# A change to a kernel

A Trainium2 kernel in raw Bass. Each change is traced through the code before it is run; then its result is given, and at the end why.

## The inputs

From the reference program:

~~~python
kernel_name = 'mk_flamingo_gated_d4_seqx_r8_1a2d3a'
~~~

The reference program's inputs, by name, type and shape:

~~~text
x: float32 [128, 64, 128]
ctx_768: float32 [128, 64, 96]
mask_BxS2_bk0: bool [128, 64]
mask_BxS2_bf1: bool [128, 64]
g_xattn: float32 [4]
g_ffn: float32 [4]
L0_xattn_W_q: float32 [128, 512]
L0_xattn_W_k: float32 [96, 512]
L0_xattn_W_v: float32 [96, 512]
L0_xattn_W_o: float32 [512, 128]
L0_xattn_b_o: float32 [128]
L0_ffn_sim_matrix: float32 [128, 16]
L0_ffn_gates: float32 [16]
L0_ffn_q_proj: float32 [16, 128, 64]
L0_ffn_k_proj: float32 [16, 128, 64]
L0_ffn_v_proj: float32 [16, 128, 64]
L0_ffn_o_proj: float32 [16, 64, 128]
L1_xattn_Wq: float32 [128, 512]
L1_xattn_Wk: float32 [96, 512]
L1_xattn_Wv: float32 [96, 512]
L1_xattn_Wo: float32 [512, 128]
L1_xattn_bo: float32 [128]
L1_ffn_w_freq_real: float32 [128, 128]
L1_ffn_w_freq_imag: float32 [128, 128]
L1_ffn_bias: float32 [128]
L2_xattn_Wq: float32 [128, 128]
L2_xattn_bq: float32 [128]
L2_xattn_Wk: float32 [96, 128]
L2_xattn_bk: float32 [128]
L2_xattn_Wv: float32 [96, 128]
L2_xattn_bv: float32 [128]
L2_xattn_Wo: float32 [128, 128]
L2_xattn_bo: float32 [128]
L2_ffn_gate_w: float32 [32, 128]
L2_ffn_gate_bias: float32 [32]
L2_ffn_expert_gate: float32 [32, 64, 128]
L2_ffn_expert_up: float32 [32, 64, 128]
L2_ffn_expert_down: float32 [32, 128, 64]
L2_ffn_shared_gate: float32 [128, 128]
L2_ffn_shared_up: float32 [128, 128]
L2_ffn_shared_down: float32 [128, 128]
L3_xattn_g_norm: float32 [128]
L3_xattn_null_kv: float32 [2, 64]
L3_xattn_Wq: float32 [128, 1024]
L3_xattn_Wkv: float32 [96, 2048]
L3_xattn_Wout: float32 [1024, 128]
L3_xattn_g_out: float32 [128]
L3_ffn_U1: float32 [128, 32]
L3_ffn_V1: float32 [32, 512]
L3_ffn_b1: float32 [512]
L3_ffn_U2: float32 [512, 32]
L3_ffn_V2: float32 [32, 128]
L3_ffn_b2: float32 [128]
~~~

## The kernel

This version passes the check below. Parts that the changes do not touch are left out, as marked.

~~~python
import concourse.bass as bass
from concourse import mybir
from contextlib import ExitStack
import numpy as np
FP = mybir.dt.float32
FR = mybir.dt.float32r
U8 = mybir.dt.uint8
ALU = mybir.AluOpType
ACT = mybir.ActivationFunctionType
AX = mybir.AxisListType
P = 128
S = 64
D = 128
DC = 96
TG = 4
GT = TG * P
HP = 8
DH = 64
# ... lines 19 to 29 left out
class Chip:
    def __init__(self, nc, ctx):
        self.nc, self.ctx, self.own, self.w = nc, ctx, [], {}
    def sbuf(self, name, shape, dt=FP):
        return self.ctx.enter_context(self.nc.sbuf_tensor(name, shape, dt))
# ... lines 35 to 46 left out
    def carve(self, area=None):
        at = [0]
        area = self.work if area is None else area
        def take(shape):
            n = int(np.prod(shape))
# ... lines 52 to 59 left out
        return take
def setup(c, d):
    nc = c.nc
    V, A, T, G = nc.vector, nc.scalar, nc.tensor, nc.gpsimd
    def res(name, shape, dt=FP):
        t = c.sbuf(name, shape, dt)
        c.w[name] = t
        return t
    ntile = c.ntile
    res("x", [P, ntile, D])
    res("ident", [P, P])
    res("tg", [P, 8])
    early = c.early = res("early", [P, 8 * 4 * D + NE0 * QKV + NE0 * DH // P * D])
    at = [0]
    def place(name, shape, parts=P):
        n = int(np.prod(shape))
        t = early[0:parts, at[0]:at[0] + n]
        c.w[name] = t if len(shape) == 1 else t.rearrange("p (a b) -> p a b", b=shape[-1])
        at[0] += n
    for n in ("l0", "l1"):
        place(n + "_wq", [4 * D]), place(n + "_wk", [4 * D], DC), place(n + "_wv", [4 * D], DC), place(n + "_wo", [4, D])
    place("l0f_w", [NE0 * QKV]), place("l0f_o", [NE0 * DH // P, D])
    at[0] = 0
    place("l2f_g", [W2N]), place("l2f_u", [W2N]), place("l2f_d", [W2N // P, D])
    res("l3_wq", [P, 8 * D])
    res("l3_wk", [DC, 8 * D])
    res("l3_wv", [DC + 1, 8 * D])
    res("l3_wo", [P, 8, D])
    res("l2_wq", [P, D]), res("l2_wk", [DC, D]), res("l2_wve", [DC, 2, DH]), res("l2_wo", [P, D])
    for n in ("l2_wq", "l2_wk", "l2_wo"):
        c.w[n] = c.w[n][:, :]
    c.w["l2_wve"] = c.w["l2_wve"][:, :, :]
    for n in ("l3_wq", "l3_wk", "l3_wv"):
        c.w[n] = c.w[n][:, :]
    c.w["l3_wo"] = c.w["l3_wo"][:, :, :]
    res("l2_bcol", [P, 3])
    res("rows", [P, 6, D])
    res("hm4", [P, 4])
    res("nkcol", [P, 1])
    res("nvcol", [P, 1])
# ... lines 100 to 106 stand in the diff
    res("l0f_sim", [P, NE0])
    res("dup", [P, P])
    res("l0f_sig", [P, NE0])
    res("causal", [P, P])
    res("iota16", [P, NE0])
    res("l2f_wr", [P, NE2])
    res("l2f_bias", [P, NE2])
    res("tri4", [P, 4, 4])
    res("ones", [P, P])
    res("simsq", [P, NE0]), res("simn2", [P, NE0])
    c.boot = Boot(c, d)
class Boot:
    def __init__(self, c, d):
        self.c, self.d = c, d
        self.xv = d["x"].rearrange("(n p) c -> p n c", p=P)
        sem = lambda n: c.sem("boot_" + n)
        self.wk, self.wq, self.wv, self.wo, self.x0, self.x1, self.x2, self.xr, self.ctx, self.ctx1 = (
            sem(n) for n in ("wk", "wq", "wv", "wo", "x0", "x1", "x2", "xr", "ctx", "ctx1"))
        self.ident, self.tg, self.gates, self.rows, self.null, self.rest = (sem(n) for n in ("ident", "tg", "gates", "rows", "null", "rest"))
        self.consts, self.squares, self.simn, self.clipped, self.power, self.tanh, self.exp, self.sig, self.rows_ready = (
            sem(n) for n in ("consts", "squares", "simn", "clipped", "power", "tanh", "exp", "sig", "rows_ready"))
        w = c.w
        self.nulls = [(w["l3_wo"], d["l3_wo"]), (w["nvcol"][:, :], d["nvcol"]), (w["gncol"][:, :], d["gncol"]),
                      (w["l3_wq"], d["l3_wq"]), (w["nkcol"][:, :], d["nkcol"])]
        self.others = [(w[n], d[n]) for n in ("l0f_w", "l0f_o")]
        self.others += [(w["dup"][:, :], d["dup"]), (w["causal"][:, :], d["causal"]), (w["iota16"][:, :], d["iota16"])]
        self.others += [(w[n], d[n]) for n in ("l1_wq", "l1_wk", "l1_wv", "l1_wo")]
        self.others += [(w[n], d[n]) for n in ("l2_wq", "l2_wk", "l2_wve", "l2_wo", "l3_wk", "l3_wv")]
        self.others += [(w["hm4"][:, :], d["hm4"]), (w["l2_bcol"][:, :], d["l2_bcol"]), (w["l3f_b1"][:, :], d["l3f_b1"]),
                        (w["l3f_u1"][:, :], d["l3f_u1"]), (w["l3f_v1"][:, :], d["l3f_v1"]),
                        (w["l3f_u2"][:, :, :], d["l3f_u2"]), (w["l3f_v2"][:, :], d["l3f_v2"]),
                        (w["l2f_wr"][:, :], d["l2f_wr"]), (w["l2f_bias"][:, :], d["l2f_bias"]), (w["tri4"][:, :, :], d["tri4"])]
    def rows_of(self, lo, hi):
        return self.c.w["x"][:, lo:hi, :], self.xv[:, lo:hi, :]
    def sync_first(self, sp):
        c, d = self.c, self.d
        sp.dma_start(*self.rows_of(0, TG)).then_inc(self.x0, 16)
        sp.dma_start(c.ctx01[0:DC, 0, :], d["ctxT"][:, 0:GT]).then_inc(self.ctx, 16)
        sp.dma_start(c.w["ident"][:, :], d["ident"]).then_inc(self.ident, 16)
        sp.dma_start(*self.rows_of(TG, 2 * TG)).then_inc(self.x1, 16)
        sp.dma_start(c.ctx01[0:DC, 1, :], d["ctxT"][:, GT:2 * GT]).then_inc(self.ctx1, 16)
    def sync_second(self, sp):
        c, d, n = self.c, self.d, self.c.ntile
        sp.dma_start(c.w["rows"][:, :, :], d["rows"]).then_inc(self.rows, 16)
# ... lines 151 to 163 left out
        c, d, A = self.c, self.d, self.c.nc.scalar
# ... lines 165 to 167 left out
        c, A = self.c, self.c.nc.scalar
# ... lines 169 to 184 left out
        c, T = self.c, self.c.nc.tensor
# ... lines 186 to 192 left out
    def vector_rows(self, ve):
        c, V = self.c, self.c.nc.vector
        ve.wait_ge(self.rows, 16)
        ve.wait_ge(self.tanh, 1)
        for row, gate in ((0, 0), (1, 1), (2, 5), (3, 2), (4, 7), (5, 3)):
            last = V.tensor_scalar(c.w["rows"][:, row, :], c.w["rows"][:, row, :], c.w["tg"][:, gate:gate + 1], None, ALU.mult)
# ... lines 199 to 213 left out
class Norm:
# ... lines 215 to 261 left out
    def bias(self, pool, g):
        c, G = self.c, self.c.nc.gpsimd
        pool.wait_ge(self.ready, g + 1)
        G.tensor_tensor(self.xg(g), self.xg(g), bc(c.w["rows"][:, self.bias_row, :], 1, TG), ALU.add).then_inc(self.biased, 1)
    def pool(self, pool, g):
        for r in range(self.n):
            self.rstd(pool, g, r)
        if self.bias_row is not None:
            self.bias(pool, g)
# ... lines 271 to 301 left out
def split_low(c, low, x, high):
    return c.nc.vector.tensor_tensor(low, x, high.bitcast(FP), ALU.subtract)
def product3(c, out, lhs, rhs):
    (lh, ll), (rh, rl) = lhs, rhs
    T = c.nc.tensor
    T.matmul(out, lh, rh, start=True, stop=False)
    T.matmul(out, lh, rl, start=False, stop=False)
    return T.matmul(out, ll, rh, start=False, stop=True)
# ... lines 310 to 317 left out
def need(eng, sem, v):
    if not isinstance(v, int) or v > 0:
        eng.wait_ge(sem, v)
# ... lines 321 to 334 left out
def wide_attention(c, d, layer, boot=None):
    nc = c.nc
    V, A, T, G = nc.vector, nc.scalar, nc.tensor, nc.gpsimd
# ... lines 338 to 349 left out
    hn, hT = c.hn, w([GT])
    cs = w([GT])
    keys_area = c.carve(c.early) if null else w
    kT, qT = [w([NJ, 2 * TG * SW]) for _ in range(2)], [keys_area([NJ, GT]) for _ in range(2)]
# ... lines 354 to 360 left out
    ch, cl = [r([GT]) for _ in range(2)], [r([GT]) for _ in range(2)]
    vh, vl = [r([TG, 3, S]) for _ in range(2)], [r([TG, 3, S]) for _ in range(2)]
    nhq = 1 if null else 2
    hh, hl = [r([GT]) for _ in range(nhq)], [r([GT]) for _ in range(nhq)]
# ... lines 365 to 368 left out
    if null:
        y = w([TG, D])
        fst, fmv, frstd = w([TG, 6]), w([TG, 2]), w([TG])
    jobs = [c.ps[:, 0, :], c.ps[:, 1, :]]
    ps_s = c.ps[:, 2:4, :].rearrange("p s (j k) -> p (s j) k", k=P)[:, :, 0:SW]
    ps_t = c.ps[:, 4, :].rearrange("p (j q) -> p j q", q=P)
    value_bank = lambda t: c.ps[:, 0 if t == 1 else 4, :]
    ps_o = c.ps[:, 5:7, 0:NJ * S].rearrange("p b (j q) -> p b j q", q=S)
    acc = c.ps[:, 7, :].rearrange("p (t c) -> p t c", c=D)
# ... lines 378 to 381 left out
    ht_full, ht_out, hq_high, hq_low, high, low = (sem(n) for n in ("ht_full", "ht_out", "hq_high", "hq_low", "high", "low"))
    v_full, v_done, k_full, k_done, q_full, q_done = (sem(n) for n in ("v_full", "v_done", "k_full", "k_done", "q_full", "q_done"))
    s_ready, s_read, max_ready, sub_ready, exp_ready = (sem(n) for n in ("s", "s_read", "max", "sub", "exp"))
    sum_ready, rec_ready, p_ready, pt_ready, pt_out = (sem(n) for n in ("sum", "rec", "p", "pt", "pt_out"))
# ... lines 386 to 409 left out
    with nc.Block() as block:
        @block.sync
        def _(sp):
            def load(dst, s, un):
                sp.dma_start(dst[0:DC, :], d["ctxT"][:, bass.ds(un.g * GT, GT)]).then_inc(s, 16)
# ... lines 415 to 421 left out
            def body(it, last):
                for u in range(2):
                    un = Unit(it, u, passes)
                    if not (u == 1 and isinstance(it, int) and it == units // 2 - 2):
                        sp.wait_ge(low, un.k + 3)
# ... lines 427 to 438 left out
        def _(pool):
            def split(un, raw=cs):
                if raw is cs:
                    pool.wait_ge(cs_in, (un.k - 1) * 16)
                G.tensor_tensor(ch[un.u][0:DC, :], raw[0:DC, :], c.zero[0:DC, 0:GT], ALU.add).then_inc(high, 1)
                pool.wait_ge(high, un.k + 1)
                G.tensor_tensor(cl[un.u][0:DC, :], raw[0:DC, :], ch[un.u][0:DC, :].bitcast(FP), ALU.subtract).then_inc(low, 1)
            def split_rows(g, i):
                pool.wait_ge(hq_high, g + 1)
                G.tensor_tensor(hl[i], hT, hh[i].bitcast(FP), ALU.subtract).then_inc(hq_low, 1)
            def spread(un, part):
                pool.wait_ge((high, low)[part], un.k + 1)
# ... lines 451 to 455 left out
            def scale_probs(n, un, t):
                pool.wait_ge(rec_ready, n + 1)
                G.tensor_tensor(pn[t % 2], pr[t % 2][:, :, 0:S], bc(rec[t % 2], 2, S), ALU.mult).then_inc(p_ready, 1)
# ... lines 459 to 463 left out
            def add(g):
                pool.wait_ge(fin_y, g + 1)
                G.tensor_tensor(y, y, bc(c.w["rows"][:, 5, :], 1, TG), ALU.mult).then_inc(fin_yg, 1)
# ... lines 467 to 484 left out
            def body(it, last):
                for u in range(2):
                    for t in range(TG):
# ... lines 488 to 519 left out
                        if t == 2 and not null and not prior and u == 0:
                            if boot:
                                pool.wait_ge(boot.rows_ready, 1)
                            norm.bias(pool, 0), norm.bias(pool, 1)
                        if t == 2 and not null and not last:
                            norm.bias(pool, un.k + 2)
# ... lines 526 to 533 left out
        def _(te):
# ... lines 535 to 555 left out
            def scores(n, un, t):
                need(te, sub_ready, n)
                te.sem_inc(scores_begun, 1)
                for j in range(NJ):
                    for b in range(2):
                        for e in range(2):
                            rows, cols = slice(e * DH, e * DH + DH), slice(t * P + b * S, t * P + b * S + S)
                            keys = slice((2 * t + b) * SW, (2 * t + b + 1) * SW)
                            last = T.matmul(ps_s[b * S:b * S + S, (e ^ b) * NJ + j, :], qT[un.u][rows, j, cols], kT[un.u][rows, j, keys],
                                            start=True, stop=True)
                last.then_inc(s_ready, 1)
            def attend(t):
                te.sem_inc(attend_begun, 1)
                for j in range(NJ):
                    for b in range(2):
                        for s in range(2):
                            e = s ^ b
                            rows = slice(s * S, s * S + S)
                            last = T.matmul(ps_o[e * DH:e * DH + DH, b, j, :], vp[t % 2][rows, e, j, :], ptT[rows, j, b * S:b * S + S],
                                            start=True, stop=True)
                last.then_inc(o_ready, 1)
            def project(n, un, t):
                te.wait_ge(ot_out, n + 1)
                if t == 0 and un.p == 0:
                    need(te, acc_out if null else added, un.g)
# ... lines 581 to 586 left out
            te.wait_ge(low, 1)
# ... lines 588 to 606 left out
            te.wait_ge(low, 2)
# ... lines 608 to 624 left out
            def step(it, u, t, last):
                un, n = Unit(it, u, passes), it * 8 + (4 * u + t)
                end = last and u == 1
                te.wait_ge(p_ready, n + 1)
                need(te, pt_out, n)
# ... lines 630 to 646 left out
                if t < 2 or not end:
# ... lines 648 to 650 left out
                    if boot and isinstance(it, int) and it == 0 and u == 0 and t == 3:
                        te.wait_ge(sub_ready, n + 2)
                        boot.tensor(te, c.ps[:, 3, S:S + NE0])
# ... lines 654 to 660 left out
                if has_target(u, t, last):
# ... lines 662 to 666 left out
                    if t == 2:
                        te.wait_ge(low, target.k + 1)
# ... lines 669 to 679 left out
        def _(act):
            def take_key(un, j, bank):
                act.wait_ge(k_full, un.k * 4 + j + 1)
                A.activation(kT[un.u][:, j, :].rearrange("p (c k) -> p c k", k=SW)[:, :, 0:S], jobs[bank].rearrange("p (c k) -> p c k", k=S),
                             ACT.Copy).then_inc(k_done, 1)
            def take_query(un, j, bank):
                act.wait_ge(q_full, un.k * 4 + j + 1)
                A.activation(qT[un.u][:, j, :], jobs[bank], ACT.Copy).then_inc(q_done, 1)
            def take_values(n, t, src):
                act.wait_ge(v_full, n + 1)
                A.activation(vp[t % 2].rearrange("p e j c -> p (e j c)"), src, ACT.Copy).then_inc(v_done, 1)
            def take_hT(g):
                act.wait_ge(ht_full, g + 1)
                need(act, hq_low, g)
                A.activation(hT, c.ps[:, 4, :], ACT.Copy).then_inc(ht_out, 1)
            def rows_high(g, i):
                act.wait_ge(ht_out, g + 1)
                A.activation(hh[i], hT, ACT.Copy).then_inc(hq_high, 1)
# ... lines 698 to 700 left out
            def mask_rows(un):
                tiles = mask[:, bass.ds(un.g * TG, TG), :]
                A.activation(nm[un.u][:, :, 0:S], tiles, ACT.Copy, bias=NEG, scale=-NEG).then_inc(nm_ready, 1)
            def weights_high(dst, src, parts):
                for p in range(passes):
                    cols = slice(p * HP * DH, (p + 1) * HP * DH)
                    A.activation(dst[0:parts, cols], src[:, cols], ACT.Copy).then_inc(w_high, 1)
# ... lines 708 to 713 left out
            A.activation(ch[0][0:DC, :], c.ctx01[0:DC, 0, :], ACT.Copy).then_inc(high, 1)
# ... lines 715 to 720 left out
            if null:
                for i in range(2):
                    last_row = slice(DC, DC + 1)
                    ones = bc(c.w["ones"][last_row, :], 1, TG * 3 * S // P)
                    A.activation(vh[i][last_row, :, :, :].rearrange("c t b k -> c (t b k)").rearrange("c (n k) -> c n k", k=P), ones, ACT.Copy,
                                 scale=-1.0)
                    A.activation(vl[i][last_row, :, :, :].rearrange("c t b k -> c (t b k)").rearrange("c (n k) -> c n k", k=P), ones, ACT.Copy,
                                 scale=0.0)
                    A.activation(kT[i].rearrange("p j (c k) -> p j c k", k=SW)[:, :, :, S],
                                 bc(c.w["nkcol"][:, 0:1].broadcast_to((P, 2 * TG)), 1, NJ), ACT.Copy)
                    A.activation(nm[i][:, :, S], c.zero[:, 0:TG], ACT.Copy).then_inc(edges, 1)
# ... lines 732 to 736 left out
            A.activation(ch[1][0:DC, :], c.ctx01[0:DC, 0 if null else 1, :], ACT.Copy).then_inc(high, 1)
# ... lines 738 to 751 left out
            def body(it, last):
                for u in range(2):
                    for t in range(TG):
# ... lines 755 to 757 left out
                        A.activation(ptT.rearrange("p j q -> p (j q)"), c.ps[:, 4, :], ACT.Copy).then_inc(pt_out, 1)
# ... lines 759 to 763 left out
                        if null:
                            A.activation(oT.rearrange("p j b q -> p b j q"), ps_o, ACT.Identity, bias=c.w["nvcol"][:, 0:1]).then_inc(ot_out, 1)
                        else:
                            A.activation(oT.rearrange("p j b q -> p b j q"), ps_o, ACT.Copy).then_inc(ot_out, 1)
                        if masked and t == 0 and not end:
                            need(act, s_read, n)
# ... lines 770 to 778 left out
                        if null and t == 0 and u == 0 and not (isinstance(it, int) and it == 0):
                            act.wait_ge(acc_ready, un.g)
                            need(act, added, un.g - 1)
                            A.activation(y.rearrange("p t c -> p (t c)"), c.ps[:, 7, :], ACT.Copy).then_inc(acc_out, 1)
# ... lines 783 to 788 left out
            if null:
                act.wait_ge(acc_ready, c.ngroup)
                act.wait_ge(added, c.ngroup - 1)
                A.activation(y.rearrange("p t c -> p (t c)"), c.ps[:, 7, :], ACT.Copy).then_inc(acc_out, 1)
        @block.vector
        def _(ve):
            def shift(n, un, t):
# ... lines 796 to 798 left out
                need(ve, exp_ready, n - 1)
# ... lines 800 to 808 left out
            def sums(n, t):
                ve.wait_ge(exp_ready, n + 1)
                need(ve, p_ready, n - 1)
# ... lines 812 to 835 left out
            def weights_low(i, dst, high_part, src, parts):
                for p in range(passes):
                    cols = slice(p * HP * DH, (p + 1) * HP * DH)
                    ve.wait_ge(w_high, i * passes + p + 1)
                    V.tensor_tensor(dst[0:parts, cols], src[:, cols], high_part[0:parts, cols].bitcast(FP), ALU.subtract).then_inc(w_low, 1)
            def context_low(un):
                ve.wait_ge(high, un.k + 1)
                V.tensor_tensor(cl[un.u][0:DC, :], c.ctx01[0:DC, 0 if null else un.k, :], ch[un.u][0:DC, :].bitcast(FP),
                                ALU.subtract).then_inc(low, 1)
# ... lines 845 to 869 left out
            def body(it, last):
                for u in range(2):
                    for t in range(TG):
# ... lines 873 to 887 left out
                        if t < 2 or not end:
                            if boot and isinstance(it, int) and it == 0 and u == 0 and t == 3:
                                ve.wait_ge(s_ready, n + 3)
                                boot.vector_second(ve, c.ps[:, 3, S:S + NE0])
# ... lines 892 to 930 left out
def narrow_attention(c, d):
    nc = c.nc
    V, A, T, G = nc.vector, nc.scalar, nc.tensor, nc.gpsimd
# ... lines 934 to 939 left out
    hn, hT = c.hn, w([GT])
    ctx = [w([GT]) for _ in range(2)]
    qT = [w([GT]) for _ in range(2)]
    kz = [w([4, GT]) for _ in range(2)]
# ... lines 944 to 946 left out
    kst = w([GT])
# ... lines 948 to 950 left out
    ps_t, ps_j = c.ps[:, 0, :].rearrange("p (j q) -> p j q", q=P), c.ps[:, 1, :]
    ps_s = c.ps[:, 2:6, :].rearrange("p r (m k) -> p (r m) k", k=P)[:, :, 0:S]
    ps_o, ps_ot = c.ps[:, 6, 0:NH * W9].rearrange("p (h i) -> p h i", i=W9), c.ps[:, 6, 256:256 + P]
    acc = c.ps[:, 7, :].rearrange("p (t c) -> p t c", c=D)
# ... lines 955 to 972 left out
    with nc.Block() as block:
        @block.sync
        def _(sp):
            def load(un):
                sp.dma_start(ctx[un.u][0:DC, :], d["ctxT"][:, bass.ds(un.k * GT, GT)]).then_inc(ctx_in[un.u], 16)
# ... lines 978 to 993 left out
        def _(pool):
            def scale_rows(g):
# ... lines 996 to 998 left out
                G.tensor_tensor(hn, norm.xg(g), bc(c.mv[:, :, 0], 2, D), ALU.subtract).then_inc(centred, 1)
                pool.wait_ge(centred, g - 1)
                G.tensor_tensor(hn, hn, bc(c.rstd[:, 0:TG], 2, D), ALU.mult).then_inc(norm.ready, 1)
            def add_bias(g):
                pool.wait_ge(norm.ready, g + 1)
                pool.sem_inc(bias_begun, 1)
                G.tensor_tensor(norm.xg(g), norm.xg(g), bc(c.w["rows"][:, 3, :], 1, TG), ALU.add).then_inc(norm.biased, 1)
# ... lines 1006 to 1010 left out
            norm.bias(pool, 0), norm.rstd(pool, 1)
            clamp_above(0, 0)
            norm.bias(pool, 1)
# ... lines 1014 to 1029 left out
        def _(te):
# ... lines 1031 to 1036 left out
            def queries(un):
                T.matmul(ps_j, wq, hT, start=True, stop=True).then_inc(q_full, 1)
# ... lines 1039 to 1048 left out
            def scores(n, un, t):
                need(te, sub_ready, n)
                for b in range(2):
                    cols = slice(t * P + b * S, t * P + b * S + S)
                    for r in range(4):
                        rows = slice(32 * r, 32 * r + 32)
                        last = T.matmul(ps_s[b * S:b * S + S, 4 * r:4 * r + 4, :], qT[un.u][rows, cols], kz[un.u][rows, :, cols],
                                        start=True, stop=True)
                last.then_inc(s_ready, 1)
            def turn_probs(n, t, half):
                te.wait_ge(exp_ready, n + 1)
                need(te, pt_out, 2 * n + half)
# ... lines 1061 to 1067 left out
            def project(n, un, t):
                te.wait_ge(ot_out, n + 1)
                if t == 0:
                    need(te, added, un.k)
# ... lines 1072 to 1074 left out
            def weigh(n, un, t):
                te.wait_ge(pt_out, 2 * n + 2)
                need(te, ot_out, n)
                te.wait_ge(v_out, un.k * 2 + 2)
                for j in range(NJ):
                    for b in range(2):
                        half = slice(b * S, b * S + S)
# ... lines 1082 to 1086 left out
            T.matmul(c.ps[:, 6, 0:D], bvb, wo, start=True, stop=True).then_inc(row_full, 1)
# ... lines 1088 to 1142 left out
        def _(act):
            def take_turned(un):
                act.wait_ge(ht_full, un.k + 1)
                A.activation(hT, ps_j, ACT.Copy).then_inc(ht_out, 1)
            def take_queries(un):
                act.wait_ge(q_full, un.k + 1)
                A.activation(qT[un.u], ps_j, ACT.Identity, bias=c.w["l2_bcol"][:, 0:1]).then_inc(q_out, 1)
            def take_first_keys(un):
                act.wait_ge(k_full, un.k + 1)
                for m in range(4):
                    last = A.activation(kz[un.u][:, m, :], ps_j, ACT.Identity, bias=bk4[:, m:m + 1], scale=c.w["hm4"][:, m:m + 1])
                last.then_inc(k_out, 1)
            def take_keys(un):
                act.wait_ge(k_full, un.k + 1)
                need(act, kz_in, (un.k - 2) * SPREAD)
                A.activation(kst, ps_j, ACT.Identity, bias=c.w["l2_bcol"][:, 1:2]).then_inc(k_out, 1)
            def take_values(un, e):
                rows = slice(e * S, e * S + S)
                act.wait_ge(v_full, un.k + 1)
                A.activation(vz[un.u][rows, :, :, e, 0:HD], ps_j[rows, :].rearrange("p (s j d) -> p s j d", s=2 * TG, d=HD),
                             ACT.Copy).then_inc(v_out, 1)
            def take_probs(n, t, half):
                act.wait_ge(pt_ready, 2 * n + half + 1)
                A.activation(ptT[t % 2][:, 4 * half:4 * half + 4, :].rearrange("p j q -> p (j q)"), c.ps[:, 0, :], ACT.Copy).then_inc(pt_out, 1)
            def take_out(n, t):
                act.wait_ge(ot_ready, n + 1)
                A.activation(oT[t % 2], ps_ot, ACT.Copy).then_inc(ot_out, 1)
# ... lines 1170 to 1202 left out
        def _(ve):
            def shift(n, t):
                ve.wait_ge(s_ready, n + 1)
                need(ve, exp_ready, n - 1)
# ... lines 1207 to 1212 left out
            def normalise(n, t):
                ve.wait_ge(pv_ready, n + 1)
                need(ve, ot_ready, n - 1)
# ... lines 1216 to 1226 left out
            for u in range(2):
                for e in range(2):
                    for rows in range(2):
                        lo = HD if e == rows else 0
                        last = V.memset(vz[u][rows * S:rows * S + S, :, :, e, lo:W9], float(e == rows))
            last.then_inc(ones_in, 1)
            ve.wait_ge(row_full, 1)
            V.scalar_tensor_tensor(out=c.w["rows"][:, 3, :], in0=c.ps[:, 6, 0:D], scalar=c.w["tg"][:, 2:3], in1=c.w["rows"][:, 3, :],
# ... lines 1235 to 1267 left out
def spectral(c, d):
    nc = c.nc
    V, A, T, G = nc.vector, nc.scalar, nc.tensor, nc.gpsimd
    n = c.ngroup
    w = c.carve()
    xT = [w([GT]) for _ in range(2)]
    gc, mean = w([D]), w([P])
    st, mv, rstd = [w([TG, 6]) for _ in range(2)], [w([TG, 2]) for _ in range(2)], [w([TG]) for _ in range(2)]
    ps_t, acc, ps_g = [c.ps[:, i, :] for i in range(2)], [c.ps[:, 2 + i, :] for i in range(2)], c.ps[:, 4, 0:D]
# ... lines 1277 to 1282 left out
    with nc.Block() as block:
        @block.gpsimd
        def _(pool):
            def deviation(g):
                r = rstd[g % 2]
                pool.wait_ge(moments, g + 1)
                need(pool, added, g - 1)
# ... lines 1290 to 1294 left out
            def bias(g):
                pool.wait_ge(added, g + 1)
                G.tensor_tensor(xg(g), xg(g), bc(c.w["rows"][:, 2, :], 1, TG), ALU.add).then_inc(biased, 1)
            G.memset(mean, 1.0 / D).then_inc(mean_in, 1)
            deviation(0), deviation(1)
            for g in range(n):
                if g + 2 < n:
                    deviation(g + 2)
                bias(g)
# ... lines 1304 to 1306 left out
        def _(te):
            def turn(g):
                need(te, t_out, g - 1)
# ... lines 1310 to 1317 left out
            for g in range(n):
                te.wait_ge(t_out, g + 1)
                need(te, added, g - 1)
                for t in range(TG):
                    last = T.matmul(acc[g % 2][:, t * D:(t + 1) * D], xT[g % 2][:, t * P:(t + 1) * P], gc, start=True, stop=True)
# ... lines 1323 to 1325 left out
        @block.scalar
        def _(act):
            for g in range(n):
                act.wait_ge(t_ready, g + 1)
                need(act, y_ready, g - 1)
                A.activation(xT[g % 2], ps_t[g % 2], ACT.Copy).then_inc(t_out, 1)
        @block.vector
        def _(ve):
            def take_moments(g):
                need(ve, scale_ready, g - 1)
                for t in range(TG):
                    last = V.bn_stats(st[g % 2][:, t, :], c.w["x"][:, g * TG + t, :])
                last.then_inc(bn, 1)
                ve.wait_ge(bn, g + 1)
                V.memset(c.pause[:, 0:1], 0.0)
                for t in range(TG):
                    last = V.bn_aggr(mv[g % 2][:, t, :], st[g % 2][:, t, :])
                last.then_inc(moments, 1)
            take_moments(0)
            ve.wait_ge(gc_full, 1)
            V.tensor_tensor(gc, c.w["l1f_g"][:, :], ps_g, ALU.subtract).then_inc(gc_in, 1)
            take_moments(1)
            for g in range(n):
                if g + 2 < n:
                    take_moments(g + 2)
                if g == n - 2:
                    ve.wait_ge(biased, 1)
                    nxt.take_moments(ve)
                ve.wait_ge(y_ready, g + 1)
                ve.wait_ge(scale_ready, g + 1)
                for t in range(TG):
                    x = c.w["x"][:, g * TG + t, :]
                    last = V.scalar_tensor_tensor(out=x, in0=acc[g % 2][:, t * D:(t + 1) * D], scalar=rstd[g % 2][:, t:t + 1], in1=x,
                                                  op0=ALU.mult, op1=ALU.add)
                last.then_inc(added, 1)
                if g == n - 2:
                    nxt.scale(ve)
def low_rank(c, d):
    nc = c.nc
    V, A, T, G = nc.vector, nc.scalar, nc.tensor, nc.gpsimd
# ... lines 1366 to 1376 stand in the diff
    t_ready, t_out, p_ready, p_out, h_ready, h_out, q_ready, q_out, y_ready, added, stored = (
        sem(s) for s in ("t", "t_out", "p", "p_out", "h", "h_out", "q", "q_out", "y", "added", "stored"))
    def xg(g):
        return c.w["x"][:, g * TG:(g + 1) * TG, :]
    with nc.Block() as block:
        @block.sync
        def _(sp):
            out = d["out"].rearrange("(n p) c -> p n c", p=P)
            for g in range(n):
                sp.wait_ge(added, g + 1)
                sp.dma_start(out[:, g * TG:(g + 1) * TG, :], xg(g)).then_inc(stored, 16)
            sp.wait_ge(stored, 16 * n)
        @block.gpsimd
        def _(pool):
            def deviation(g):
                r = rstd[g % 2]
                pool.wait_ge(moments, g + 1)
                G.tensor_tensor(r, mv[g % 2][:, :, 1], c.w["eps"][:, 0:TG], ALU.add).then_inc(eps_added, 1)
                pool.wait_ge(eps_added, g + 1)
                G.tensor_tensor(r, r, c.w["half"][:, 0:TG], ALU.pow).then_inc(scale_ready, 1)
            def bias(g):
                pool.wait_ge(ready, g + 1)
                G.tensor_tensor(xg(g), xg(g), bc(c.w["rows"][:, 4, :], 1, TG), ALU.add).then_inc(biased, 1)
            for g in range(n):
                if g + 1 < n:
                    deviation(g + 1)
                bias(g)
        @block.tensor
        def _(te):
            def turn(g):
                te.wait_ge(ready, g + 1)
                need(te, t_out, g)
                for t in range(TG):
                    last = T.transpose(ps_t[:, t * P:(t + 1) * P], hn[g % 2][:, t, :], c.w["ident"][:, :])
                last.then_inc(t_ready, 1)
# ... lines 1412 to 1425 stand in the diff
                for j in range(4):
                    last = T.matmul(ps_q[j * R:(j + 1) * R, :], u2[:, j, :], hid[:, j, :], start=True, stop=True)
                last.then_inc(q_ready, 1)
            def finish(g):
                te.wait_ge(q_out, g + 1)
                need(te, added, g)
                for t in range(TG):
                    last = T.matmul(acc[:, t * D:(t + 1) * D], up[:, t * P:(t + 1) * P], v2[:, :], start=True, stop=True)
                last.then_inc(y_ready, 1)
            for i in range(-4, n):
                if 0 <= i:
                    finish(i)
                if 0 <= i + 1 < n:
                    lower_again(i + 1)
                if 0 <= i + 2 < n:
                    widen(i + 2)
                if 0 <= i + 3 < n:
                    lower(i + 3)
                if i + 4 < n:
                    turn(i + 4)
        @block.scalar
        def _(act):
            def take_hT(g):
                act.wait_ge(t_ready, g + 1)
                need(act, p_ready, g)
# ... lines 1451 to 1463 stand in the diff
                        gelu(i + 2, j)
                if 0 <= i + 3 < n:
                    take_low(i + 3)
                if i + 4 < n:
                    take_hT(i + 4)
        @block.vector
        def _(ve):
            def take_moments(g):
                need(ve, scale_ready, g - 1)
                for t in range(TG):
                    last = V.bn_stats(st[g % 2][:, t, :], c.w["x"][:, g * TG + t, :])
                last.then_inc(bn, 1)
                ve.wait_ge(bn, g + 1)
                V.memset(c.pause[:, 0:1], 0.0)
                for t in range(TG):
                    last = V.bn_aggr(mv[g % 2][:, t, :], st[g % 2][:, t, :])
                last.then_inc(moments, 1)
            def scale(g):
                ve.wait_ge(scale_ready, g + 1)
                need(ve, t_ready, g - 1)
                for t in range(TG):
                    last = V.tensor_scalar(hn[g % 2][:, t, :], c.w["x"][:, g * TG + t, :], mv[g % 2][:, t, 0:1], rstd[g % 2][:, t:t + 1],
                                           ALU.subtract, ALU.mult)
                last.then_inc(ready, 1)
            def take_up(g):
                ve.wait_ge(q_ready, g + 1)
                need(ve, y_ready, g)
                V.tensor_copy(up, ps_q).then_inc(q_out, 1)
            def add(g):
                ve.wait_ge(y_ready, g + 1)
                ve.wait_ge(biased, g + 1)
                V.scalar_tensor_tensor(out=xg(g), in0=acc.rearrange("p (t c) -> p t c", c=D),
                                       scalar=c.w["tg"][:, 7:8], in1=xg(g), op0=ALU.mult, op1=ALU.add).then_inc(added, 1)
            for i, s in enumerate((bn, moments, eps_added, scale_ready, ready)):
                V.memset(c.marks[:, i:i + 1], 0.0).then_inc(s, 1)
            for i in range(-4, n):
                if i + 5 < n:
                    take_moments(i + 5)
                if 0 < i + 4 < n:
                    scale(i + 4)
                if 0 <= i + 1 < n:
# ... lines 1505 to 1507 left out
def experts(c, d):
    nc = c.nc
    V, A, T, G = nc.vector, nc.scalar, nc.tensor, nc.gpsimd
# ... lines 1511 to 1515 left out
    hT = [w([GT]), w([GT])]
    r = c.carve(c.parts)
    hTh, hTl = [r([GT]), r([GT])], [r([GT]), r([GT])]
    wgh, wgl, wuh, wul = (r([W2N]) for _ in range(4))
    sg, aT = [w([GT]), w([GT])], [w([GT]), w([GT])]
    wT, wb = [w([GT]), w([GT])], [w([GT]) for _ in range(WR)]
# ... lines 1522 to 1525 left out
    ps_g, ps_u = (tuple(c.ps[:, i + j, :] for j in range(2)) for i in (0, 2))
    acc, ps_x = (c.ps[:, 6, :], c.ps[:, 4, :]), c.ps[:, 7, :]
    FIRST = 4 * P
    pieces = (slice(0, FIRST), slice(FIRST, W2N))
# ... lines 1530 to 1534 left out
    high_ready, low_ready, w_high, w_low = sem("high"), sem("low"), sem("w_high"), sem("w_low")
    wb_in, rows_in = [sem(f"wb{i}") for i in range(WR)], sem("rows")
    rows = [nc.dram_tensor(f"expert_rows{i}", [NE2, GT], FP).ap() for i in range(2)]
# ... lines 1538 to 1542 left out
    with nc.Block() as block:
        @block.sync
        def _(sp):
            def spread(g, u):
                sp.wait_ge(x_out, g * 3 + 3)
                sp.dma_start(rows[u], wT[u][0:NE2, :]).then_inc(rows_in, 16)
                sp.wait_ge(rows_in, g * 16 + 16)
                for j in range(NR):
                    if not (isinstance(g, int) and g == 0 and j < WR):
                        sp.wait_ge(a_ready, g * NB + (j - WR + 1) if j >= WR else g * NB + (j - WR))
                    for e in range(2):
                        sp.dma_start(wb[j % WR][e * I2:(e + 1) * I2, :],
                                     rows[u][2 * j + e:2 * j + e + 1, :].broadcast_to((I2, GT))).then_inc(wb_in[j % WR], 16)
# ... lines 1556 to 1566 left out
        def _(te):
# ... lines 1568 to 1573 left out
            def router(g, u):
                te.wait_ge(x_out, g * 3 + 1)
                for t in range(TG):
                    last = T.matmul(ps_x[:, t * NE2:(t + 1) * NE2], hT[u][:, t * P:(t + 1) * P], c.w["l2f_wr"][:, :],
# ... lines 1578 to 1584 left out
            def gate_up(g, u, j):
# ... lines 1586 to 1590 left out
                cols = slice(j * P, (j + 1) * P)
                product3(c, ps_g[b], (wgh[:, cols], wgl[:, cols]), (hTh[u], hTl[u]))
                product3(c, ps_u[b], (wuh[:, cols], wul[:, cols]), (hTh[u], hTl[u])).then_inc(gu_ready, 1)
            def down(g, u, j):
                m, b = at(g, u, j)
                te.wait_ge(a_ready, m + 1)
                if j == 0:
                    need(te, added, g)
                for t in range(TG):
                    last = T.matmul(acc[u][:, t * D:(t + 1) * D], aT[b][:, t * P:(t + 1) * P], c.w["l2f_d"][:, j, :],
# ... lines 1601 to 1622 left out
        def _(act):
            def take_hT(g, u):
                act.wait_ge(x_ready, g * 3 + 1)
                A.activation(hT[u], ps_x, ACT.Copy).then_inc(x_out, 1)
# ... lines 1627 to 1633 left out
            def take_weights(g, u):
                act.wait_ge(x_ready, g * 3 + 3)
                A.activation(wT[u][0:NE2, :], ps_x[0:NE2, :], ACT.Copy).then_inc(x_out, 1)
            act.sem_inc(added, 1)
            act.wait_ge(c.l2f_in, 48)
            for cols in pieces:
                A.activation(wgh[:, cols], c.w["l2f_g"][:, cols], ACT.Copy).then_inc(w_high, 1)
                A.activation(wuh[:, cols], c.w["l2f_u"][:, cols], ACT.Copy).then_inc(w_high, 1)
# ... lines 1642 to 1657 left out
        def _(ve):
# ... lines 1659 to 1745 left out
            def split(g, u):
                ve.wait_ge(x_out, g * 3 + 1)
                split_high(c, hTh[u], hT[u]).then_inc(high_ready, 1)
                ve.wait_ge(high_ready, g + 1)
                split_low(c, hTl[u], hT[u], hTh[u]).then_inc(low_ready, 1)
            def weights_low(i):
                for k, (low, high, name) in enumerate(((wgl, wgh, "l2f_g"), (wul, wuh, "l2f_u"))):
                    ve.wait_ge(w_high, 2 * i + k + 1)
                    split_low(c, low[:, pieces[i]], c.w[name][:, pieces[i]], high[:, pieces[i]]).then_inc(w_low, 1)
# ... lines 1755 to 1762 left out
            def body(g, u, last_pair):
# ... lines 1764 to 1785 left out
                V.scalar_tensor_tensor(out=xg, in0=acc[u].rearrange("p (t c) -> p t c", c=D), scalar=c.w["tg"][:, 6:7], in1=xg,
# ... lines 1787 to 1795 left out
def gated_attention(c, d):
    nc = c.nc
    V, A, T, G = nc.vector, nc.scalar, nc.tensor, nc.gpsimd
# ... lines 1799 to 1801 left out
    hn, hT = c.hn, [w([GT]) for _ in range(2)]
    hw = [w([2, GT]) for _ in range(NHW)]
    wide, split = [w([2, GT]) for _ in range(NW)], [w([2, GT]) for _ in range(NM)]
    qk, kT, v2, vd = w([GT]), w([GT]), w([GT]), w([TG, P])
    sm, ex, pn, pT = w([TG, P]), w([TG, P]), w([TG, P]), w([TG, P])
    mixed = [w([2, GT]) for _ in range(NM)]
    rwT, rw = [w([GT]) for _ in range(2)], [w([TG, NE0]) for _ in range(2)]
# ... lines 1809 to 1815 left out
    ps_q, ps_v = [c.ps[:, i, :] for i in range(2)], [c.ps[:, 2 + i, :] for i in range(2)]
    ps_s, ps_m, ps_a, acc = (c.ps[:, 4 + i, :] for i in range(4))
    dup = c.w["dup"]
    rows = nc.dram_tensor("gate_rows", [n * NE0, GT], FP).ap()
    norm, nxt = Norm(c, "f0_ln", hn), Ahead(c, "f0")
    sem = lambda s: c.sem("f0_" + s)
    ht_full, ht_out, r_ready, r_read, n2_ready, rn_ready, gexp, rw_ready, link, wt_full, wt_out, rows_in = (
        sem(s) for s in ("ht_full", "ht_out", "r", "r_read", "n2", "rn", "gexp", "rw", "link", "wt_full", "wt_out", "rows"))
# ... lines 1824 to 1826 left out
    s_ready, s_read, nmx_ready, exp_ready, rec_ready, p_ready, pt_ready, pt_out, at_ready, mixed_ready, y_ready, added = (
# ... lines 1828 to 1831 left out
    with nc.Block() as block:
        @block.sync
        def _(sp):
            def rows_out(g, u):
                sp.wait_ge(wt_out, g + 1)
                sp.dma_start(rows[bass.ds(g * NE0, NE0), :], rwT[u][0:NE0, :]).then_inc(rows_in, 16)
                sp.wait_ge(rows_in, g * 16 + 16)
            def spread_wide(g, u, p):
                if not (isinstance(g, int) and g == 0 and p < NW):
                    sp.wait_ge(hw_ready, g * NP + (p - NW + 1) if p >= NW else g * NP - (NW - 1 - p))
                sp.dma_start(wide[p % NW], rows[bass.ds(g * NE0 + 2 * p, 2), :].unsqueeze(0).broadcast_to((P, 2, GT))).then_inc(wide_in[p % NW], 16)
            def spread_split(g, u, i):
                if not (isinstance(g, int) and g == 0):
                    sp.wait_ge(mixed_ready, g * NM - (NM - 1 - i))
                for e in range(2):
                    src = rows[bass.ds(g * NE0 + 4 * i, 4), :].rearrange("(j e) k -> e j k", e=2)[e:e + 1, :, :]
                    sp.dma_start(split[i][e * DH:(e + 1) * DH, :, :], src.broadcast_to((DH, 2, GT))).then_inc(split_in, 16)
# ... lines 1849 to 1888 left out
        def _(te):
            def turn(g):
                te.wait_ge(norm.ready, g + 1)
                need(te, wt_out, g)
# ... lines 1893 to 1895 left out
            def router(g, u):
                te.wait_ge(ht_out, g + 1)
                for t in range(TG):
                    last = T.matmul(ps_m[:, t * NE0:(t + 1) * NE0], hT[u][:, t * P:(t + 1) * P], c.w["l0f_sim"][:, :],
# ... lines 1900 to 1906 left out
            def project(g, u, p):
                te.wait_ge(hw_ready, g * NP + p + 1)
                if p == 0:
                    need(te, v2_out, g - 1)
# ... lines 1911 to 1918 left out
            def values(g):
                te.wait_ge(v2_out, g + 1)
                need(te, pt_out, g)
# ... lines 1922 to 1924 left out
            def scores(g):
                te.wait_ge(k_in, g * 16 + 16)
                te.wait_ge(vd_out, g + 1)
                for t in range(TG):
                    cols = slice(t * P, (t + 1) * P)
                    last = T.matmul(ps_s[:, cols], qk[0:DH, cols], kT[0:DH, cols], start=True, stop=True)
                last.then_inc(s_ready, 1)
            def turn_probs(g):
                te.wait_ge(p_ready, g + 1)
# ... lines 1934 to 1936 left out
            def attend(g):
                te.wait_ge(pt_out, g + 1)
                need(te, mixed_ready, g * NM)
# ... lines 1940 to 1942 left out
            def back(g, i):
                te.wait_ge(mixed_ready, g * NM + i + 1)
                if i == 0:
                    need(te, added, g)
# ... lines 1947 to 1952 left out
            def spectrum():
                te.wait_ge(dft_in, 32)
                for out, terms in ((c.ps[:, 4, 0:P], (0, 1)), (c.ps[:, 4, P:2 * P], (1, 2))):
# ... lines 1956 to 1958 left out
            def spectral_weight():
                te.wait_ge(freq_out, 1)
                for i in range(2):
                    last = T.matmul(c.ps[:, 6, 0:P], freq[:, i, :], dft[:, 3 + i, :], start=(i == 0), stop=(i == 1))
# ... lines 1963 to 1997 left out
        def _(act):
            def take_hT(g, u):
                act.wait_ge(ht_full, g + 1)
                A.activation(hT[u], ps_m, ACT.Copy).then_inc(ht_out, 1)
# ... lines 2002 to 2010 left out
            def take_gates(g, u):
                act.wait_ge(wt_full, g + 1)
                A.activation(rwT[u][0:NE0, :], ps_m[0:NE0, :], ACT.Copy).then_inc(wt_out, 1)
            def take_products(g, u):
                act.wait_ge(pair_done, g * NP + NP)
                A.activation(qk, ps_q[u], ACT.Copy).then_inc(qk_out, 1)
                A.activation(v2, ps_v[u], ACT.Copy).then_inc(v2_out, 1)
            def take_values(g):
                act.wait_ge(vd_full, g + 1)
                A.activation(vd.rearrange("p t d -> p (t d)"), ps_s, ACT.Copy).then_inc(vd_out, 1)
            def probs(g):
                act.wait_ge(nmx_ready, g + 1)
                for t in range(TG):
                    last = A.activation(ex[:, t, :], sm[:, t, :], ACT.Exp, bias=nmx[:, t:t + 1], accum_out=esum[:, t:t + 1])
                last.then_inc(exp_ready, 1)
            def take_probs(g):
                act.wait_ge(pt_ready, g + 1)
                A.activation(pT.rearrange("p t q -> p (t q)"), ps_s, ACT.Copy).then_inc(pt_out, 1)
            take_hT(0, 0), squares(0)
            act.wait_ge(freq_full, 1)
            A.activation(freq.rearrange("p n w -> p (n w)"), c.ps[:, 4, 0:2 * P], ACT.Copy).then_inc(freq_out, 1)
# ... lines 2032 to 2034 left out
            A.activation(c.w["l1f_g"][:, :], c.ps[:, 6, 0:P], ACT.Copy).then_inc(spec_out, 1)
# ... lines 2036 to 2052 left out
        def _(ve):
# ... lines 2054 to 2116 left out
            def weight(g, u, p):
# ... lines 2118 to 2120 left out
                V.tensor_tensor(hw[p % NHW], bc(hT[u], 1, 2), wide[p % NW], ALU.mult).then_inc(hw_ready, 1)
# ... lines 2122 to 2132 left out
            def normalise(g):
# ... lines 2134 to 2136 left out
                V.tensor_tensor(pn, ex, bc(rec, 2, P), ALU.mult).then_inc(p_ready, 1)
            def add(g):
                ve.wait_ge(y_ready, g + 1)
                xg = norm.xg(g)
                V.scalar_tensor_tensor(out=xg, in0=acc.rearrange("p (t c) -> p t c", c=D), scalar=c.w["tg"][:, 4:5], in1=xg,
# ... lines 2142 to 2191 left out
def program(nc, d, layers=range(8)):
    ctx = ExitStack()
    with ctx:
# ... lines 2195 to 2197 left out
        c.ps = ctx.enter_context(nc.psum_tensor("ps", [P, 8, 512], FP))
# ... lines 2199 to 2209 left out
        for layer in layers:
            parts = {0: 8 * GT + 12 * P * 2 + 24 * D, 2: 8 * GT + 12 * P * 2 + 24 * D, 5: 4 * GT + 4 * W2N, 6: 6 * GT + 12 * P * 2 + 48 * D}
# ... lines 2212 to 2237 left out
def layouts(i):
    f = np.float32
    ca = np.ascontiguousarray
    a = {}
    nb = i["x"].shape[0]
    a["x"] = i["x"].reshape(nb * S, D)
    a["ctxT"] = ca(i["ctx_768"].reshape(nb * S, DC).T)
    for name, key in (("mask0", "mask_BxS2_bk0"), ("mask1", "mask_BxS2_bf1")):
        m = i[key].reshape(nb // 2, 2, 1, S).transpose(1, 2, 0, 3)
        a[name] = ca(np.broadcast_to(m, (2, S, nb // 2, S)).reshape(P, nb // 2, S))
    rep = lambda v: np.broadcast_to(np.asarray(v).reshape(1, -1), (P, np.asarray(v).size))
    chunks = lambda w: ca(w.reshape(-1, P, w.shape[-1]).transpose(1, 0, 2))
    a["gates"] = ca(rep(np.concatenate([i["g_xattn"], i["g_ffn"]])))
    a["rows"] = ca(np.stack([rep(i[k]) for k in ("L0_xattn_b_o", "L1_xattn_bo", "L1_ffn_bias", "L2_xattn_bo", "L3_ffn_b2",
                                                 "L3_xattn_g_out")], 1))
    kv3 = i["L3_xattn_Wkv"]
    for n, (wq, wk, wv, wo) in (("l0", [i["L0_xattn_W_" + k] for k in "qkvo"]), ("l1", [i["L1_xattn_W" + k] for k in "qkvo"]),
                                ("l3", (i["L3_xattn_Wq"], kv3[:, :kv3.shape[1] // 2], kv3[:, kv3.shape[1] // 2:], i["L3_xattn_Wout"]))):
        a[n + "_wq"], a[n + "_wk"], a[n + "_wo"] = wq, wk, chunks(wo)
        a[n + "_wv"] = wv.reshape(DC, -1, 4, 2, DH).transpose(0, 1, 3, 2, 4).reshape(DC, -1)
    a["l3_wv"] = np.concatenate([a["l3_wv"], np.tile(i["L3_xattn_null_kv"][1], 16)[None]], 0)
    a["l2_wq"], a["l2_wk"], a["l2_wo"] = (i["L2_xattn_W" + k] for k in "qko")
    a["l2_wve"] = i["L2_xattn_Wv"].reshape(DC, 8, 2, 8).transpose(0, 2, 1, 3).reshape(DC, 2, DH)
    a["l2_bcol"] = ca(np.stack([i["L2_xattn_bq"], i["L2_xattn_bk"], i["L2_xattn_bv"]], 1))
    a["gncol"] = ca(i["L3_xattn_g_norm"].reshape(P, 1))
    a["nkcol"] = ca(np.concatenate([i["L3_xattn_null_kv"][0]] * 2).reshape(P, 1))
    a["nvcol"] = ca(np.concatenate([i["L3_xattn_null_kv"][1]] * 2).reshape(P, 1))
    p = np.arange(P)
    a["hm4"] = (p[:, None] // 8 % 4 == np.arange(4)[None, :]).astype(f)
    a["ident"] = np.eye(P, dtype=f)
    a["dup"] = (p[:, None] % DH == p[None, :] % DH).astype(f)
    a["causal"] = np.where((p[:, None] // S == p[None, :] // S) & (p[None, :] <= p[:, None]), 0, NEG).astype(f)
    a["iota16"] = np.broadcast_to(16.0 - np.arange(16, dtype=f), (P, 16)).copy()
    a["tri4"] = np.broadcast_to((np.arange(4)[None, :] < np.arange(4)[:, None]).astype(f), (P, 4, 4)).copy()
    ang = 2 * np.pi * ((p[:, None] * p[None, :]) % P) / P
    cos, sin = np.cos(ang).astype(f), np.sin(ang).astype(f)
    a["dft"] = ca(np.stack([cos, sin, -cos, cos / P, sin / P], 1).astype(f))
    a["wri"] = ca(np.stack([i["L1_ffn_w_freq_real"], i["L1_ffn_w_freq_imag"]], 1))
    a["l0f_w"] = ca(np.concatenate([i[f"L0_ffn_{k}_proj"] for k in "qkv"], 2).transpose(1, 0, 2).reshape(P, NE0 * QKV))
    a["l0f_o"] = chunks(i["L0_ffn_o_proj"].reshape(NE0 * DH, D))
    a["sim"] = i["L0_ffn_sim_matrix"]
    a["gates0"] = ca(rep(i["L0_ffn_gates"]))
    a["l2f_wr"] = ca(i["L2_ffn_gate_w"].T)
    a["l2f_bias"] = ca(rep(i["L2_ffn_gate_bias"]))
    for n, k in (("g", "gate"), ("u", "up")):
        a["l2f_" + n] = ca(np.concatenate([i[f"L2_ffn_expert_{k}"].reshape(NE2 * I2, D), i[f"L2_ffn_shared_{k}"]], 0).T)
# ... lines 2284 to 2290 stand in the diff
def kernel(**inputs):
    import concourse.bacc as bacc
    from concourse.bass_utils import run_bass_kernel_spmd
    arrays = layouts({k: np.asarray(v) for k, v in inputs.items()})
    nc = bacc.Bacc("TRN2", target_bir_lowering=False, num_devices=1)
    d = {n: nc.dram_tensor("in_" + n, a.shape, mybir.dt.from_np(a.dtype), kind="ExternalInput").ap()
         for n, a in arrays.items()}
    d["out"] = nc.dram_tensor("out", arrays["x"].shape, FP, kind="ExternalOutput").ap()
    program(nc, d)
    r = run_bass_kernel_spmd(nc, [{"in_" + n: a for n, a in arrays.items()}], core_ids=[0])
    return r.results[0]["out"].reshape(inputs["x"].shape)
~~~

## The check

Each version is built for the chip and then run in the instruction-level simulator with its race detector on. The run must end, and the outputs must be finite and agree with the reference within bounds. A version can fail by a data race, a semaphore race, a deadlock, NaN or inf, wrong values, a read of memory that it has not written, or a refusal by the build. The simulator fills memory that was never written with NaN and refuses most reads of bytes that still belong to an earlier tile.

## Change 1, to the kernel above

~~~diff
--- before.py
+++ after.py
@@ -100,7 +100,7 @@
     res("gncol", [P, 1])
     res("l1f_g", [P, D])
     c.ctx01 = res("ctx01", [P, 2, GT])
-    res("l3f_u1", [P, P]), res("l3f_v1", [P, P]), res("l3f_u2", [P, 4, 32]), res("l3f_v2", [P, D])
+    res("l3f_u1", [P, P]), res("l3f_v1", [P, 4 * P]), res("l3f_u2", [P, 4, 32]), res("l3f_v2", [P, D])
     res("l3f_b1", [P, 4])
     res("eps", [P, TG])
     res("half", [P, 16])
@@ -1366,11 +1366,11 @@
     n, R = c.ngroup, 32
     w = c.carve()
     hn = [c.hn, w([TG, P])]
-    hT, low, up = w([GT]), w([GT]), w([GT])
+    hT, low, up = w([GT]), w([P]), w([GT])
     hid = w([4, GT])
     st, mv, rstd = [w([TG, 6]) for _ in range(2)], [w([TG, 2]) for _ in range(2)], [w([TG]) for _ in range(2)]
     ps_t, ps_p, ps_q, acc = (c.ps[:, i, :] for i in (0, 1, 2, 3))
-    ps_h = [c.ps[:, 4 + j, :] for j in range(4)]
+    ps_h = c.ps[:, 4:8, :].rearrange("p t (j q) -> p t j q", q=P)
     u1, v1, u2, v2 = (c.w["l3f_" + k] for k in ("u1", "v1", "u2", "v2"))
     sem = lambda s: c.sem("f3_" + s)
     bn, moments, eps_added, scale_ready, ready, biased = (sem(s) for s in ("bn", "moments", "eps", "rstd", "hn", "biased"))
@@ -1412,14 +1412,17 @@
             def lower(g):
                 te.wait_ge(t_out, g + 1)
                 need(te, p_out, g)
-                T.matmul(ps_p, u1[:, :], hT, start=True, stop=True).then_inc(p_ready, 1)
+                for t in range(TG):
+                    last = T.matmul(ps_p[t * R:(t + 1) * R, 0:P], u1[:, 0:R], hT[:, t * P:(t + 1) * P], start=True, stop=True)
+                last.then_inc(p_ready, 1)
             def widen(g):
                 te.wait_ge(p_out, g + 1)
                 need(te, h_out, g * 4)
                 for j in range(4):
-                    rows = slice(j * R, (j + 1) * R)
-                    last = T.matmul(ps_h[j], v1[rows, :], low[rows, :], start=True, stop=True)
-                last.then_inc(h_ready, 1)
+                    for t in range(TG):
+                        rows = slice(t * R, (t + 1) * R)
+                        last = T.matmul(ps_h[:, t, j, :], v1[rows, j * P:(j + 1) * P], low[rows, :], start=True, stop=True)
+                    last.then_inc(h_ready, 1)
             def lower_again(g):
                 te.wait_ge(h_out, g * 4 + 4)
                 need(te, q_out, g)
@@ -1451,13 +1454,13 @@
                 A.activation(hT, ps_t, ACT.Copy).then_inc(t_out, 1)
             def take_low(g):
                 act.wait_ge(p_ready, g + 1)
-                need(act, h_ready, g)
-                A.activation(low, ps_p, ACT.Copy).then_inc(p_out, 1)
+                need(act, h_ready, g * 4)
+                A.activation(low, ps_p[:, 0:P], ACT.Copy).then_inc(p_out, 1)
             def gelu(g, j):
+                act.wait_ge(h_ready, g * 4 + j + 1)
                 if j == 0:
-                    act.wait_ge(h_ready, g + 1)
                     need(act, q_ready, g)
-                A.activation(hid[:, j, :], ps_h[j], ACT.Gelu_apprx_tanh, bias=c.w["l3f_b1"][:, j:j + 1]).then_inc(h_out, 1)
+                A.activation(hid[:, j, :].rearrange("p (t q) -> p t q", q=P), ps_h[:, :, j, :], ACT.Gelu_apprx_tanh, bias=c.w["l3f_b1"][:, j:j + 1]).then_inc(h_out, 1)
             for i in range(-4, n):
                 for j in range(4):
                     if 0 <= i + 2 < n:
@@ -2284,7 +2287,7 @@
     down = i["L2_ffn_expert_down"].transpose(0, 2, 1).reshape(NE2 * I2, D)
     a["l2f_d"] = chunks(np.concatenate([down, i["L2_ffn_shared_down"].T], 0))
     a["l3f_u1"], a["l3f_v2"] = np.tile(i["L3_ffn_U1"], (1, 4)), np.tile(i["L3_ffn_V2"], (4, 1))
-    a["l3f_v1"] = i["L3_ffn_V1"].reshape(32, 4, P).transpose(1, 0, 2).reshape(P, P)
+    a["l3f_v1"] = np.tile(i["L3_ffn_V1"], (4, 1))
     a["l3f_u2"] = i["L3_ffn_U2"].reshape(4, P, 32).transpose(1, 0, 2)
     a["l3f_b1"] = ca(i["L3_ffn_b1"].reshape(4, P).T)
     return {k: ca(v) for k, v in a.items()}
~~~

### Trace

1. The hunks, in order:
   - `res("l3f_v1", ...)` goes from `[P, P]` to `[P, 4 * P]`, which is 1536 more bytes per partition in a resident tensor.
   - `low` goes from `w([GT])` to `w([P])`. `ps_h` goes from a list of four whole banks (4 to 7, one per `j`) to a view of banks 4:8 indexed `[p, t, j, q]`.
   - `lower` becomes four matmuls into `ps_p[t * R:(t + 1) * R, 0:P]`, bank 1. It still increments `p_ready` once.
   - `widen` becomes 16 matmuls in a `j`, `t` nest. `h_ready` is now incremented once per `j`, so four times per group.
   - `take_low` waits on `h_ready` at `g * 4` and copies `ps_p[:, 0:P]`. `gelu` waits on `h_ready` at `g * 4 + j + 1` and reads `ps_h[:, :, j, :]`.
   - The host array `l3f_v1` is now `np.tile(V1, (4, 1))`.

2. Host array and DMA. `V1` was reshaped before as `(32, 4, P)`, so it is 32 x 512. Tiling four times gives 128 x 512, which matches `[P, 4 * P]`. `(w["l3f_v1"][:, :], d["l3f_v1"])` in `others` loads the full tensor, so every new column is written under that name. The wait for that load is not in the changed lines and does not depend on the shape. The old layout put chunk `j` on partitions `32j..32j+31`; the new one has all of V1 on each quadrant. `l3f_u1` stays tiled four times along columns, so `u1[:, 0:R]` is exactly U1.

3. Space. The resident tensor adds 1536 bytes and `low` in the work area gives up 1536 bytes. Whether `low_rank` sets the size of the work area cannot be formed from the printed lines. Growth is small, so no sum is made.

4. `lower(g)`. For `t = 2`: stationary `u1[:, 0:32]`, K = 128, M = 32; moving `hT[:, 256:384]`, N = 128; output on partitions 64..95, columns 0..127 of bank 1. The start partitions 0, 32, 64, 96 are column-tile positions. The Trainium skill's TensorE page gives just this placement for small M. All four matmuls read rows from partition 0, so the row tile is the same and only the column tile differs; different column tiles may use one bank. Each has `start=True` and clears flags only in its own quadrant. Does one increment on the last matmul cover all four? The TensorE page states that matmuls complete in program order, so it does. All 128 partitions of `ps_p[:, 0:P]` are written before `take_low` reads them. Closed.

5. `low` reuse. `take_low(g)` overwrites `low`, which `widen(g-1)` reads. After `widen(g-1)`, `h_ready` stands at `4g`, and `need(act, h_ready, g * 4)` waits for that. For `g = 0` no wait is needed; for `g = 1` it is 4; for `g = n-1` it is `4(n-1)`. Closed by that line. `lower(g)` rewriting `ps_p` is held by `need(te, p_out, g)`.

6. Values in `widen` and `gelu`. For `j = 1, t = 2`: `v1[64:96, 128:256]` with `low[64:96, :]` gives the hidden chunk 1 for tokens of tile 2, at bank 6, columns 128..255. Both operands start on partition 64, K = 32, M = 128. The output has 128 columns, inside one bank. `gelu(g, 1)` reads `[P, 4, 128]` with a step of one bank (512 elements) along the same partition and writes `hid[:, 1, :]` as `(t q)`. The token order matches `hT`, so `lower_again` gets the same `hid` contents as before. No value fault. The bias column `j` fits the chunk `j`.

7. Row tiles in one bank. Could two row tiles write one bank at the same time? Row tile `t` always writes bank `4 + t`, for every `j`. Row tile 0 only uses bank 4, row tile 3 only bank 7. No two row tiles share a bank. Repeated `start=True` in bank 4 for `j = 0..3` clears bits, not data, and nothing accumulates. Closed.

8. Semaphore counts. `widen(0)` takes `h_ready` 0 to 4, and `gelu(0, j)` waits for 1, 2, 3, 4. A middle group `g = 2` takes 8 to 12 and waits for 9 to 12. The last group ends at `4n`. `h_out` is incremented once per gelu; `widen(g)` needs `4g` and `lower_again(g)` waits for `4g + 4`. On the first trips: `i = -4` `turn(0)`, `take_hT(0)`; `i = -3` `lower(0)`, `take_low(0)`; `i = -2` `widen(0)`, gelus of 0. No cycle appears, and only TensorE increments `h_ready`.

9. What runs beside what in `widen`? Before the change the single `last.then_inc(h_ready, 1)` came after all writes to banks 4..7, and the first gelu waited for it. Now the increment is inside the `j` loop. After `j = 0`, `t = 3`, `h_ready` is 1 and ScalarE may start `gelu(0, 0)`, reading columns 0..127 of banks 4, 5, 6 and 7. TensorE goes straight on to `j = 1, t = 0`, writing columns 128..255 of bank 4 on partitions 0..127, then banks 5, 6, 7. Is there a wait between them? The only waits in `widen` stand before the loop: `te.wait_ge(p_out, g + 1)` and `need(te, h_out, g * 4)`. With `g = 0` the latter is empty; for a later `g` it covers only the previous group's gelus.

10. Does ScalarE hold back by another path? `gelu(g, 0)` also has `need(act, q_ready, g)`, which concerns the previous group's `lower_again`, issued before `widen(g)` on TensorE. The preceding `take_low` and `take_hT` wait on earlier TensorE work too. Nothing makes `gelu(g, 0)` wait for `h_ready` of `4g + 2`. So the 12 matmuls of `j = 1..3` are unordered against the read of `j = 0`; similarly `gelu(g, 1)` is unordered against `j = 2, 3`.

11. The bytes are disjoint, so does it matter? The Trainium skill's PSUM page says that a TensorE write and a ScalarE read of the same bank and quadrant at once collide even on disjoint columns, raise `PSUM_COLLISION`, and may give the reader wrong data. It asks for guarding by bank and quadrant, not by address. Here all four banks and all four quadrants are shared. The old layout kept one bank per `j`; the new one spreads each `j` over every bank, while handing over per `j`. This is a bank conflict that repeats in every group.

12. `lower_again` and `finish` use banks 2 and 3 and are unchanged. `hid` chunks overwritten by `gelu(g, 0..3)` are protected by the wait on `q_ready` at `j == 0`, and ScalarE issues the later chunks behind it. Nothing more there.

13. Weighing. Values, counts, shapes and the reuse of `low` close. The one fault is the missing order between `widen`'s later columns and the first gelus in banks 4..7. It is reached first in group 0, and it involves no shared bytes, so it shows only as a PSUM bank conflict. The forecast is that conflict; the remaining doubt is whether overlap in a bank with disjoint columns is flagged.

Verdict before the run: it fails with a data race (chance of passing: 10 in 100).

### Result

The version failed with a data race.

~~~text
PsumBankConflict: PSUM bank conflict (core 0): Activation READ(ps) and the earlier PE WRITE(ps) both use PSUM bank 4, partitions 0-31, and nothing orders them: the earlier instruction is PE instruction #20578 and engine Activation is only synchronized with PE instructions through #20569.
Prior Instruction I-18408 :  PE Matmult out=[dt.float32@ps_set+2432:[[4096, 128], [1, 128]]] in=[dt.float32@work8_set+1024:[[26112, 32], [1, 128]], dt.float32@l3f_v1_set+384:[[512, 32], [1, 128]]] start_tensor_calc=True stop_tensor_calc=True tile_size=(32, 128) tile_position=(0, 0) 
Current Instruction I-19056 : ACT Activation wait:S[f3_h]>=1 out=[dt.float32@work8_set+1664:[[26112, 128], [1, 512]]] in=[dt.float32@ps_set+2048:[[4096, 128], [512, 4], [1, 128]], dt.float32@l3f_b1_set:[[4, 128], [1, 1]], 1, 0] func=ActivationFunctionType.Gelu_apprx_tanh  update:S[f3_h_out]++1
~~~

## Trying a fix

Steps 9 to 11 found this. `S[f3_h]>=1` is `gelu(0, 0)`, ordered through PE #20569, the last matmul of `j = 0`. PE #20578 is nine later: `j = 3`, `t = 0`, at 2432 = 4 * 512 + 384. The gelu wait must cover all 16 matmuls.

~~~diff
--- before.py
+++ after.py
@@ -1458,5 +1458,5 @@
                 A.activation(low, ps_p[:, 0:P], ACT.Copy).then_inc(p_out, 1)
             def gelu(g, j):
-                act.wait_ge(h_ready, g * 4 + j + 1)
+                act.wait_ge(h_ready, g * 4 + 4)
                 if j == 0:
                     need(act, q_ready, g)
~~~

`gelu(g, 0)` now waits for the last increment of `widen(g)`, so no write to banks 4 to 7 remains beside the four reads. `widen(g + 1)` still needs `h_out` at `4g + 4`, so its writes and increments follow those reads. `widen` waits on nothing from its own gelus, so no cycle arises. Space is unchanged. The remaining risk is a fault that the early stop hid, such as wrong values in the new layout. Chance of passing: 93 in 100.

The patched version passed the check.

The run confirms that releasing every gelu of a group at `g * 4 + 4` closes the bank conflict, and that the early stop hid no second fault that the check finds; the patched version was not run on a chip. The patch cures the fault. It gives up the handover per `j`: `gelu(g, 0)` no longer overlaps the later columns of `widen(g)`. The first three increments of each group now release nothing, so the increment could instead stand after the `j` loop, with the counts changed to match.

## Why change 1 failed

The deciding rule stands in the Trainium skill's PSUM page: two engines on one bank and quadrant need an order, even with disjoint columns. In the original kernel, one increment of `h_ready` after all of `widen`'s writes, awaited before the first gelu, gave this protection.

The fault is real on a chip: by the PSUM page, such accesses raise `PSUM_COLLISION` where they overlap in time, and the read may return wrong data.

The trace in hindsight. The forecast before the run was right. Steps 9, 10 and 11 decided it and hold: the early increment, the absence of another ordering path, and the bank-and-quadrant rule. The result settles step 13's doubt: disjoint columns in one bank are flagged. Step 3 left the size of the work area open; the build reached simulation. The patched version passed with the new layout and all 16 matmuls kept, which bears out the closing of values and shapes in steps 2 and 6.

To carry over. When a PSUM layout is changed so that several loop indices share a bank, check that a per-index semaphore handover does not let one engine into a bank and quadrant that another engine is still using, even at disjoint columns.
